# A change to a kernel

A Trainium2 kernel in raw Bass. Each change is traced through the code before it is run; then its result is given, and at the end why.

## The inputs

From the reference program:

~~~python
kernel_name = 'mk_seq_postln_d1_jaxref_r4_2e080e'
_drawn_inputs = setup_inputs
def setup_inputs(seed: int=0):
    np.random.seed(seed)
    _w = jnp.asarray
    def _L0_attn_setup():
        import jax, jax.numpy as jnp
        import numpy as np
        D_MODEL = 512
        N_HEADS = 16
        HEAD_DIM = D_MODEL // N_HEADS
        LN_EPS = 1e-06
        NEG_INF = float('-inf')
        def _layernorm_scale_only(x, scale):
            mean = jnp.mean(x, axis=-1, keepdims=True)
            var = jnp.var(x, axis=-1, keepdims=True)
            return (x - mean) * jax.lax.rsqrt(var + LN_EPS) * scale
        key = jax.random.key(seed)
        ks = jax.random.split(key, 4)
        B, S = (2, 512)
        x = jax.random.normal(ks[0], (B, S, D_MODEL), dtype=jnp.float32)
        Wqkv = jax.random.normal(ks[1], (D_MODEL, 3 * D_MODEL), dtype=jnp.float32) * 0.02
        q_ln_scale = jnp.ones((D_MODEL,), dtype=jnp.float32)
        k_ln_scale = jnp.ones((D_MODEL,), dtype=jnp.float32)
        out_W = jax.random.normal(ks[2], (D_MODEL, D_MODEL), dtype=jnp.float32) * 0.02
        return {'x': x, 'Wqkv': Wqkv, 'q_ln_scale': q_ln_scale, 'k_ln_scale': k_ln_scale, 'out_W': out_W}
    _L0_attn_in = _L0_attn_setup()
    def _L0_ffn_setup():
        import jax, jax.numpy as jnp
        import numpy as np
        ZERO_POINT = 128.0
        def _dequant(wq, scale):
            return (wq.astype(jnp.float32) - ZERO_POINT) * scale[:, None]
        key = jax.random.key(seed)
        ks = jax.random.split(key, 7)
        H, I = (512, 2048)
        B, S = (2, 512)
        hidden_state = jax.random.normal(ks[0], (B, S, H), dtype=jnp.float32)
        gate_w = jax.random.randint(ks[1], (I, H), 0, 64, dtype=jnp.int32)
        up_w = jax.random.randint(ks[2], (I, H), 0, 64, dtype=jnp.int32)
        down_w = jax.random.randint(ks[3], (H, I), 0, 64, dtype=jnp.int32)
        gate_scale = jax.random.uniform(ks[4], (I,), dtype=jnp.float32) * 0.02
        up_scale = jax.random.uniform(ks[5], (I,), dtype=jnp.float32) * 0.02
        down_scale = jax.random.uniform(ks[6], (H,), dtype=jnp.float32) * 0.02
        return {'hidden_state': hidden_state, 'gate_w': gate_w, 'gate_scale': gate_scale, 'up_w': up_w, 'up_scale': up_scale, 'down_w': down_w, 'down_scale': down_scale}
    _L0_ffn_in = _L0_ffn_setup()
    _d = {'L0_attn_x': _L0_attn_in['x'], 'L0_attn_Wqkv': _L0_attn_in['Wqkv'], 'L0_attn_q_ln_scale': _L0_attn_in['q_ln_scale'], 'L0_attn_k_ln_scale': _L0_attn_in['k_ln_scale'], 'L0_attn_out_W': _L0_attn_in['out_W'], 'L0_ffn_gate_w': _L0_ffn_in['gate_w'], 'L0_ffn_gate_scale': _L0_ffn_in['gate_scale'], 'L0_ffn_up_w': _L0_ffn_in['up_w'], 'L0_ffn_up_scale': _L0_ffn_in['up_scale'], 'L0_ffn_down_w': _L0_ffn_in['down_w'], 'L0_ffn_down_scale': _L0_ffn_in['down_scale']}
    _x0 = _d['L0_attn_x']
    _d['L0_attn_x'] = jax.random.normal(jax.random.fold_in(jax.random.key(seed), 1), (1, 4096, 512), dtype=_x0.dtype)
    del _x0
    return _d
def setup_inputs(seed=0):
    import zlib
    import numpy as np
    out = dict(_drawn_inputs(seed))
    spreads = {'L0_attn_q_ln_scale': (1.0, 0.6), 'L0_attn_k_ln_scale': (1.0, 0.6)}
    factors = {}
    for name, (base, spread) in spreads.items():
        noise = np.random.default_rng([zlib.crc32(name.encode()), seed]).standard_normal(out[name].shape)
        drawn = base * np.exp(spread * noise) if base else spread * noise
        out[name] = jnp.asarray(drawn.astype(out[name].dtype))
    for name, factor in factors.items():
        out[name] = (out[name] * factor).astype(out[name].dtype)
    return out
~~~

## The kernel

This version passes the check below. Parts that the changes do not touch are left out, as marked.

~~~python
from contextlib import ExitStack
import concourse.bass as bass
from concourse import mybir
F32 = mybir.dt.float32
F32R = mybir.dt.float32r
BF16 = mybir.dt.bfloat16
I32 = mybir.dt.int32
ALU = mybir.AluOpType
ACT = mybir.ActivationFunctionType
AX = mybir.AxisListType
P = 128
S = 4096
D = 512
HEADS = 16
HD = D // HEADS
INNER = 2048
CH = 512
NCH = S // CH
ST = CH // P
DC = D // P
HG = P // HD
NG = HEADS // HG
IC = INNER // P
# ... lines 24 to 27 left out
BOUND = 60.0
WHOLE = 4096.0
ROWS = 3 * HD + 2
# ... lines 31 to 36 left out
def project(nc, io, dr, keep):
    ACCS = 4
    NU, NJ = 3 * ST, 2 * DC
# ... lines 40 to 52 left out
    with ExitStack() as c:
        sb = lambda n, s, d=F32: c.enter_context(nc.sbuf_tensor(n, s, d))
        sem = lambda n: c.enter_context(nc.semaphore(n))
# ... lines 56 to 61 left out
        normed = sb("normed_qk", [P, 2, 2, ST, D])
# ... lines 63 to 66 left out
        ow_hi, ow_lo = keep["ow_hi"], keep["ow_lo"]
        v_out = sb("v_out", [P, 2, D])
        ident = sb("ident", [P, P])
# ... lines 70 to 77 left out
        mix = sb("mix", [P, DC])
        mix_root = sb("mix_root", [P, DC])
# ... lines 80 to 87 stand in the diff
        norms = [c.enter_context(nc.psum_tensor(f"norms_{n}", [P, 512], F32)) for n in "qk"]
        x_in = [sem(f"x_in{dc}") for dc in range(DC)]
# ... lines 90 to 98 left out
        turned = sem("turned")
        high_done = sem("high_done")
# ... lines 101 to 107 stand in the diff
        qk_normed = sem("qk_normed")
# ... lines 109 to 120 stand in the diff
        def _(sp):
            def load_x(n, dc):
                sp.dma_start(x_raw[:, dc, :], xs[dc][:, bass.ds(n * CH, CH)]).then_inc(x_in[dc], 16)
# ... lines 124 to 129 left out
            sp.dma_start(dr["shift"].rearrange("a h (u s) -> (a h u) s", u=4), zeros[:]).then_inc(zero_stored, 16)
# ... lines 131 to 134 left out
            def body(n, c, par, before, after, half):
# ... lines 136 to 139 left out
                for (st, m), jobs in plan(before, after):
                    if m == 2:
                        sp.wait_ge(v_taken, ST * n + st + 1)
                        sp.nop(nofuse=True)
                        sp.dma_start(dr["v"].rearrange("(t p) d -> t p d", p=P)[bass.ds(n * ST + st, 1)].rearrange("t p d -> (t p) d"),
                                     v_out[:, st % 2, :]).then_inc(v_stored[st % 2], 16)
                    for own, i in jobs:
                        o = n if own else c
                        sp.wait_ge(high_done, NJ * o + i + 1 + 2)
                        sp.nop(nofuse=True)
                        sp.wait_ge(low_done, NJ * o + i + 1 + 2)
                        sp.nop(nofuse=True)
                        g = i % DC
                        for part, to in ((part_hi, ("q_hi", "k_hi")), (part_lo, ("q_lo", "k_lo"))):
# ... lines 154 to 163 stand in the diff
            pool.wait_ge(fin_pool, 1)
            pool.affine_select(out=ident[:], in_=ident[:], compare_op=ALU.not_equal, fill=1.0, base=0,
# ... lines 166 to 171 left out
            with pool.Fori(0, NCH) as n:
                for st in range(ST):
                    root(n, st, 0)
# ... lines 175 to 182 stand in the diff
            pe.sem_inc(low_done, 2)
            def wait_bank(n, c, units, u):
# ... lines 185 to 194 left out
            def product(bank, par, st, m, dc):
                rows = slice(st * P, (st + 1) * P)
                for a, (x, w) in enumerate(((x_hi, w_hi), (x_hi, w_lo), (x_lo, w_hi))):
                    ins = pe.matmul(bank[:], x[:, par, dc, rows], w[:, dc, m * D:(m + 1) * D],
                                    start=dc == 0 and a == 0, stop=dc == DC - 1 and a == 2)
                return ins
            def unit(n, c, par, units, u):
# ... lines 202 to 205 left out
                for dc in range(DC):
                    ins = product(acc[u % ACCS], par, st, m, dc)
                ins.then_inc(acc_full, 1)
            def job(o, par, i):
# ... lines 210 to 212 left out
                for st in range(ST):
                    g = i % DC
                    ins = pe.transpose(turn[i % 2][:, st * P:(st + 1) * P], normed[:, par, i // DC, st, g * P:(g + 1) * P], ident[:])
# ... lines 216 to 223 left out
            def body(n, c, par, before, after, half):
# ... lines 225 to 227 left out
                for u, (_, jobs) in enumerate(steps):
                    if before or u >= 3:
                        unit(n, c, par, units, u)
                    elif u == 0:
                        for dc in range(DC):
                            pe.wait_ge(w_low_done, dc + 1)
                            pe.wait_ge(x_low, dc + 1)
                            for m in range(3):
                                ins = product(acc[m], par, 0, m, dc)
# ... lines 237 to 246 left out
                while due:
                    norm(*due.pop(0))
# ... lines 249 to 254 stand in the diff
                act.wait_ge(x_in[dc], 16 * n + 16)
                act.activation(x_hi[:, par, dc, :], x_raw[:, dc, :], ACT.Copy).then_inc(x_high, 1)
            for dc in range(DC):
                act.wait_ge(wqkv_in[dc], 16)
                act.activation(w_hi[:, dc, :], w_raw[:, dc, :], ACT.Copy).then_inc(w_high_done, 1)
                high_x(0, 0, dc)
            act.wait_ge(scales_ready, 2)
            act.sem_inc(norms_done, 2)
            def high(o, i):
                act.wait_ge(turned, NJ * o + i + 1)
# ... lines 265 to 290 left out
        def _(dve):
# ... lines 292 to 296 left out
            for h in range(HG):
                ins = dve.memset(select[h * HD:(h + 1) * HD, h:h + 1], 1.0)
# ... lines 299 to 360 left out
            dve.wait_ge(norms_read, 2 + 2 * NCH)
# ... lines 362 to 371 stand in the diff
    PB = 7
    RING = 3
    steps = [(ch, kb) for ch in range(NCH) for kb in range(ST * (ch + 1))]
    NS = len(steps)
    first = [steps.index((ch, 0)) for ch in range(NCH)]
# ... lines 377 to 388 left out
    WT = 3 * IC // NG
# ... lines 390 to 398 left out
    with ExitStack() as c:
        sb = lambda n, s, d=F32: c.enter_context(nc.sbuf_tensor(n, s, d))
        sem = lambda n: c.enter_context(nc.semaphore(n))
# ... lines 402 to 404 left out
        probs = sb("probs", [P, PB, HG, CH])
        total = sb("total", [P, 2, HG, CH])
        ones = sb("ones", [P, HD])
        ctx_out = sb("ctx_out", [P, 2, CH])
        sums_out = sb("sums_out", [P, 2, CH])
# ... lines 410 to 419 stand in the diff
        k_in = [sem(f"k_in{j}") for j in range(NCH)]
# ... lines 421 to 428 left out
        begun = sem("begun")
# ... lines 430 to 444 stand in the diff
        g_masked = sem("g_masked")
# ... lines 446 to 453 left out
        NU = len(units)
# ... lines 455 to 475 left out
        def store(eng, g, ch):
            eng.wait_ge(sums_taken, NCH * g + ch + 2)
            eng.nop(nofuse=True)
            eng.dma_start(dr["sums"].rearrange("n (g h) s -> n g h s", h=HG)[ch, bass.ds(g, 1), :, :]
                          .rearrange("g h s -> (g h) s"), sums_out[0:P:HD, ch % 2, :]).then_inc(ctx_stored[ch % 2], 16)
            eng.wait_ge(ctx_taken, NCH * g + ch + 2)
            eng.nop(nofuse=True)
            eng.dma_start(dr["ctx"].rearrange("(g r) s -> g r s", r=P)[bass.ds(g, 1), :, ch * CH:(ch + 1) * CH]
                          .rearrange("g r s -> (g r) s"), ctx_out[:, ch % 2, :]).then_inc(ctx_stored[ch % 2], 16)
# ... lines 485 to 491 stand in the diff
                    for j in range(NCH):
                        k_load(sp, g, j, g_in)
                    for ch in range(NCH):
                        done = [u for u, x in enumerate(units) if x[0] < ch]
# ... lines 496 to 506 left out
            def group(g, before):
# ... lines 508 to 523 left out
                def load_int(j):
                    sp.wait_ge(floated, WT * g + j + 1)
                    sp.nop(nofuse=True)
                    sp.dma_start(wq_int[:, j % 2, :], io["wq"][bass.ds(g * WT + j, 1)].rearrange("a p x -> (a p) x"))\
                      .then_inc(int_in[j % 2], 16)
                def store_float(j):
                    sp.wait_ge(floated, WT * g + j + 1 + 2)
# ... lines 531 to 538 stand in the diff
                load_int(1)
                for j in range(2, NCH):
                    load("kv", j)
                if before is not None:
                    store(sp, before, NCH - 1)
                for ch in range(2, NCH):
                    load("q", ch)
                    store(sp, g, ch - 2)
                    for j in tiles_after[ch - 1]:
# ... lines 548 to 561 stand in the diff
            with pool.If(general):
# ... lines 563 to 566 left out
                with pool.Fori(0, NG) as g:
# ... lines 568 to 579 left out
            def turn_float(g, j):
# ... lines 581 to 592 left out
                pool.tensor_tensor(whole[:], whole[:], wq_square[:], ALU.add).then_inc(whole_done, 1)
            with pool.Fori(0, NG) as g:
                for t in range(NS):
                    if diagonal(t):
                        pool.wait_ge(exped, 2 * NS * g + 2 * t + 2 + RING)
                        view = probs[:, t % PB, :, cut(t):cut(t) + P]
                        pool.nop(nofuse=True)
                        pool.affine_select(out=view, in_=view, compare_op=ALU.is_ge, fill=0.0, base=0,
                                           pattern=[[0, HG], [1, P]], channel_multiplier=-1).then_inc(masked, 1)
# ... lines 602 to 609 stand in the diff
            with pe.If(general):
                pe.wait_ge(ones_ready, 1 + NCH)
                pe.sem_inc(g_read, 2)
                with pe.Fori(0, NG) as g:
                    for u, (ch, h, qt, kc) in enumerate(units):
# ... lines 615 to 617 left out
                        pe.matmul(score[u % 2][:, 0, :], qstk[0:ROWS, 0, h, qt * P:(qt + 1) * P],
                                  kstk[0:ROWS, h, kc * CH:(kc + 1) * CH], start=True, stop=True).then_inc(g_scored, 1)
# ... lines 620 to 626 left out
            def scores(g, t):
# ... lines 628 to 633 left out
                for p in range(2):
                    u = 2 * t + p
                    pe.wait_ge(exped, 2 * NS * g + u + 1)
                    for i in range(2):
                        h = 2 * p + i
                        ins = pe.matmul(score[u % RING][:, i, cut(t):], kstk[0:ROWS, h, kb * P:(kb + 1) * P],
                                        qstk[0:ROWS, ch % 2, h, cut(t):], start=True, stop=True)
                    ins.then_inc(scored, 1)
            def weigh(g, t):
# ... lines 643 to 652 left out
                for h in range(HG):
                    ins = pe.matmul(ctx[h * HD:(h + 1) * HD, n0:], values[:, kb, h * HD:(h + 1) * HD],
                                    probs[:, t % PB, h, n0:], start=kb == 0, stop=end)
                if by_pe(t):
# ... lines 657 to 659 left out
                    for h in range(HG):
                        ins = pe.matmul(sums[h * HD:(h + 1) * HD, n0:], ones[:], probs[:, t % PB, h, n0:],
# ... lines 662 to 708 left out
        def _(dve):
# ... lines 710 to 715 left out
            with dve.If(general):
                with dve.Fori(0, NG) as g:
                    for u, (ch, h, qt, kc) in enumerate(units):
# ... lines 719 to 723 left out
                        else:
                            e = edges.index(u)
                            dve.wait_ge(g_masked, len(edges) * g + e + 1)
                            dve.tensor_reduce(g_part[:, kc:kc + 1], g_copy[:, e % 2, :], AX.X, ALU.max).then_inc(g_read, 1)
                            dve.wait_ge(g_read, NU * g + u + 1 + 2)
                            col = h * KB + ch * ST + qt
                            dve.tensor_reduce(g_max[:, col:col + 1], g_part[:, 0:ch + 1], AX.X, ALU.max).then_inc(g_top, 1)
                    dve.wait_ge(g_turned, g + 1)
                    dve.tensor_scalar(g_full, score[2][:, 0, 0:P], -1.0, None, ALU.mult).then_inc(g_ident, 1)
# ... lines 733 to 735 left out
                    dve.tensor_tensor(g_lo, g_full, g_hi.bitcast(F32), ALU.subtract).then_inc(g_split, 1)
# ... lines 737 to 742 stand in the diff
                dve.wait_ge(totaled, NCH * g + ch + 1 + 2)
                dve.wait_ge(ctx_stored[ch % 2], 32 * (NCH // 2) * g + 32 * (ch // 2) + 32)
                dve.tensor_copy(sums_out[:, ch % 2, :], sums[:]).then_inc(sums_taken, 1)
            with dve.Fori(0, NG) as g:
                for t in range(NS):
                    ch, kb = steps[t]
                    if not by_pe(t) and (kb or not ch):
# ... lines 750 to 759 left out
                            dve.tensor_tensor(into, probs[:, (t - 1) % PB, :, cut(t):], now, ALU.add).then_inc(added, 2)
# ... lines 761 to 775 stand in the diff
    full = [("ic", i) for i in range(9)] + [("o", 0), ("ic", 9), ("ic", 10), ("o", 1), ("ic", 11), ("ic", 12), ("ic", 13),
                                            ("t", 0), ("ic", 14), ("t", 1), ("ic", 15)]
    short = [x for x in full if x[0] == "ic"]
    head = [("o", 0), ("o", 1), ("t", 0), ("t", 1)]
    NJ, NHEAD = len(full), len(head)
    FREE = 2
    with ExitStack() as c:
        sb = lambda n, s, d=F32: c.enter_context(nc.sbuf_tensor(n, s, d))
        sem = lambda n: c.enter_context(nc.semaphore(n))
        wg = sb("wg_sb", [P, IC, D], F32R)
        wu = sb("wu_sb", [P, IC, D], F32R)
        wd = sb("wd_sb", [P, IC, D], F32R)
        ow_hi, ow_lo = keep["ow_hi"], keep["ow_lo"]
# ... lines 789 to 806 stand in the diff
        veps = sb("veps3", [P, 2, ST])
        rstd = sb("rstd3", [P, 2, ST])
        inv_in = y_raw
        sums_flat = hidden[:, 0, :]
        inv_flat = hidden[:, 1, :]
        slot = [[c.enter_context(nc.psum_tensor(f"slot{s}{b}", [P, CH], F32)) for b in range(2)] for s in range(2)]
        y = [c.enter_context(nc.psum_tensor(f"y{st}", [P, D], F32)) for st in range(ST)]
# ... lines 814 to 816 left out
        ident_ready = sem("ident_ready3")
# ... lines 818 to 826 stand in the diff
        c_ready = sem("c_ready")
        slot_full = sem("slot_full")
        slot_free = sem("slot_free")
        high_ready = sem("high_ready")
        gated = sem("gated")
        h_made = sem("h_made")
        h_high = sem("h_high")
        h_ready = sem("h_ready")
# ... lines 835 to 842 left out
        normed = [sem(f"normed{k}") for k in range(2)]
        block = c.enter_context(nc.Block())
        def start(n):
# ... lines 846 to 854 stand in the diff
        def inv_load(sp, n):
            for h in range(HG):
                sp.dma_start(inv_in[h * HD:(h + 1) * HD, :, :],
# ... lines 858 to 884 stand in the diff
            def store(n, par, st):
                sp.wait_ge(normed[1], ST * n + st + 1)
                sp.nop(nofuse=True)
                sp.dma_start(io["out"].rearrange("(m p) d -> m p d", p=P)[bass.ds(n * ST + st, 1)]
                             .rearrange("m p d -> (m p) d"), x1[:, par, st, :]).then_inc(out_stored[par], 16)
            def body(n, c, par, before, after, pairs):
                if after:
                    half_load(sp, n + 1, 0)
                    half_load(sp, n + 1, 1)
# ... lines 894 to 899 stand in the diff
                if before:
# ... lines 901 to 908 left out
        def _(pool):
# ... lines 910 to 927 left out
            for st in range(ST):
# ... lines 929 to 958 stand in the diff
                        pe.wait_ge(slot_free, t_end(n) + FREE)
                    if first_chunk:
                        pe.wait_ge(w_in[i], 48)
                    for q, w in enumerate((wg, wu)):
                        for dc in range(DC):
                            for a, x in enumerate((xt_hi, xt_lo)):
                                ins = pe.matmul(slot[pos % 2][q][:], v(w[:, i, dc * P:(dc + 1) * P]), v(x[:, par, dc, :]),
                                                start=dc == 0 and a == 0, stop=dc == DC - 1 and a == 1)
                    ins.then_inc(slot_full, 1)
                def down(n, i, first_chunk):
# ... lines 969 to 971 left out
                    for st in range(ST):
                        for a, x in enumerate((h_hi, h_lo)):
                            ins = pe.matmul(y[st][:], v(x[:, i % 2, st * P:(st + 1) * P]), v(wd[:, i, :]),
                                            start=i == 0 and a == 0, stop=i == IC - 1 and a == 1)
                    ins.then_inc(downed, 1)
                def body(n, c, par, before, after, pairs):
                    for pos, (kind, i) in enumerate(full if after else short):
                        j = start(n) + pos
                        if kind == "o":
                            project_out(j, pos, n + 1, i)
                        elif kind == "t":
                            transpose(j, pos, n + 1, 1 - par, i)
                        else:
                            gate_up(j, pos, n, par, i, not before)
                            if i:
# ... lines 987 to 999 stand in the diff
                program(lambda ap: ap)
        @block.scalar
        def _(act):
# ... lines 1003 to 1010 stand in the diff
                    if kind == "t":
                        high(j, pos, n + 1, 1 - par, i)
                    elif kind == "ic":
                        act.wait_ge(slot_full, j + 1)
                        act.wait_ge(h_ready, IC * n + i + 1)
                        act.activation(hidden[:, i % 2, :], slot[pos % 2][0][:], ACT.Silu,
                                       scale=gate_scale[:, i:i + 1]).then_inc(gated, 1)
# ... lines 1018 to 1023 stand in the diff
            dve.memset(minus_half[:], -0.5).then_inc(half_ready, 1)
            dve.sem_inc(half_used, 2)
# ... lines 1026 to 1044 stand in the diff
                dve.wait_ge(summed[k], at)
                dve.bn_stats(stats[:, k, :], rows).then_inc(measured[k], 1)
                dve.wait_ge(measured[k], at)
                dve.nop(nofuse=True)
# ... lines 1049 to 1051 left out
            def norm_end(k, n, par, st):
                rows = x1[:, par, st, :]
                dve.wait_ge(rooted[k], ST * n + st + 1)
                dve.tensor_scalar(rows, rows, mv[:, k, st, 0:1], rstd[:, k, st:st + 1], ALU.subtract, ALU.mult)\
                   .then_inc(normed[k], 1)
            def residual(j, pos, n, par, h, stored):
                dve.wait_ge(slot_full, j + 1)
                if h == 0:
                    dve.wait_ge(out_stored[par], stored)
                for q in range(HALF):
                    ins = dve.tensor_tensor(x1[:, par, h * HALF + q, :], slot[pos % 2][q][:], x_in[:, h, q, :], ALU.add)
                    ins.then_inc(summed[0], 1)
                dve.wait_ge(summed[0], ST * n + h * HALF + HALF)
                dve.sem_inc(slot_free, 1)
                dve.sem_inc(half_used, 1)
# ... lines 1067 to 1077 stand in the diff
                dve.wait_ge(gated, k)
                hid = hidden[:, i % 2, :]
                dve.scalar_tensor_tensor(hid, slot[pos % 2][1][:], up_scale[:, i:i + 1], hid, ALU.mult, ALU.mult)\
                   .then_inc(slot_free, 1)
                dve.wait_ge(slot_free, j + 1 + FREE)
# ... lines 1083 to 1095 left out
            def body(n, c, par, before, after, pairs):
                waiting = []
                for pos, (kind, i) in enumerate(full if after else short):
# ... lines 1099 to 1104 left out
                    else:
# ... lines 1106 to 1109 left out
                        if before and i == 0:
                            take_y(n - 1, 1 - par)
                        if before and 1 <= i <= ST:
                            add_y(n - 1, 1 - par, i - 1)
                            waiting = [(1, n - 1, 1 - par, i - 1)]
# ... lines 1115 to 1128 stand in the diff
            take_y(NCH - 1, 1)
            for st in range(ST):
                add_y(NCH - 1, 1, st)
                if st:
                    norm_end(1, NCH - 1, 1, st - 1)
            norm_end(1, NCH - 1, 1, ST - 1)
# ... lines 1135 to 1137 left out
def build(nc, io):
    def scratch(name, shape, dt):
        return nc.dram_tensor(name, shape, dt, kind="Internal").ap()
    dr = {
        "q_hi": scratch("q_hi", (D, S), F32), "q_lo": scratch("q_lo", (D, S), F32),
        "k_hi": scratch("k_hi", (D, S), F32), "k_lo": scratch("k_lo", (D, S), F32),
        "v": scratch("v_rows", (S, D), F32),
        "shift": scratch("shift", (2, HEADS, S), F32),
        "ctx": scratch("ctx", (D, S), F32),
        "sums": scratch("sums", (NCH, HEADS, CH), F32),
        "inverse": scratch("inverse", (NCH, HEADS, CH), F32),
# ... lines 1149 to 1157 stand in the diff
def kernel(**inputs):
    import numpy as np
    import concourse.bacc as bacc
    from concourse.bass_utils import run_bass_kernel_spmd
    x, wqkv, q_scale, k_scale, out_w, gate_w, gate_scale, up_w, up_scale, down_w, down_scale = (
# ... lines 1163 to 1182 left out
~~~

## The check

Each version is built for the chip and then run in the instruction-level simulator with its race detector on. The run must end, and the outputs must be finite and agree with the reference within bounds. A version can fail by a data race, a semaphore race, a deadlock, NaN or inf, wrong values, a read of memory that it has not written, or a refusal by the build. The simulator fills memory that was never written with NaN and refuses most reads of bytes that still belong to an earlier tile.

## Change 1, to the kernel above

~~~diff
--- before.py
+++ after.py
@@ -80,8 +80,8 @@
         norm_max = sb("norm_max", [P, 2, NCH])
         norm_top = sb("norm_top", [P, 2])
         check = sb("check", [P, 1])
-        check_all = sb("check_all", [P, 1])
-        flag_f = sb("flag_f", [P, 1])
+        check_top = sb("check_top", [1, 1])
+        flag_f = sb("flag_f", [1, 1])
         zeros = sb("zeros", [P, 2 * HEADS * S // P])
         turn = [c.enter_context(nc.psum_tensor(f"turn{i}", [P, 512], F32)) for i in range(2)]
         acc = [c.enter_context(nc.psum_tensor(f"acc{i}", [P, 512], F32)) for i in range(ACCS)]
@@ -101,7 +101,7 @@
         low_done = sem("low_done")
         acc_full = sem("acc_full")
         v_taken = sem("v_taken")
-        v_stored = [sem(f"v_stored{i}") for i in range(2)]
+        v_stored = keep["v_stored"]
         vstat = sem("vstat")
         var_ready = sem("var_ready")
         rstd_ready = sem("rstd_ready")
@@ -109,12 +109,12 @@
         sq_ready = sem("sq_ready")
         norms_done = sem("norms_done")
         norms_read = sem("norms_read")
-        parts_stored = [sem(f"parts_stored{i}") for i in range(4)]
-        zero_stored = sem("zero_stored")
+        parts_stored, zero_stored = keep["parts_stored"], keep["zero_stored"]
         ow_in = sem("ow_in")
         ow_high = sem("ow_high")
         fin = sem("fin")
         fin_pool = sem("fin_pool")
+        check_turned = sem("check_turned")
         block = c.enter_context(nc.Block())
         xs = io["x_t"].rearrange("(c p) s -> c p s", p=P)
         @block.sync
@@ -154,10 +154,6 @@
                             sp.dma_start(dr[to[i // DC]][g * P:(g + 1) * P, bass.ds(o * CH, CH)], part[:, i % 4, :].bitcast(F32))\
                                .then_inc(parts_stored[i % 4], 16)
             over_chunks(sp, body)
-            sp.wait_ge(zero_stored, 16)
-            for s_, k in ((parts_stored, 32 + 64 * NCH), (v_stored, 16 + 32 * NCH)):
-                for one in s_:
-                    sp.wait_ge(one, k)
         @block.gpsimd
         def _(pool):
             pool.memset(ident[:], 0.0).then_inc(fin_pool, 1)
@@ -175,8 +171,6 @@
                     root(n, st, 1)
             pool.wait_ge(ow_high, 1)
             pool.tensor_tensor(ow_lo[:], ow_raw[:], ow_hi[:].bitcast(F32), ALU.subtract).then_inc(fin_pool, 1)
-            pool.wait_ge(fin, 2)
-            pool.partition_all_reduce(check_all[:], check[:], P, bass.bass_isa.ReduceOp.max).then_inc(fin_pool, 1)
         @block.tensor
         def _(pe):
             pe.sem_inc(high_done, 2)
@@ -249,6 +243,10 @@
             pe.wait_ge(ident_ready, 1)
             pe.wait_ge(dconst, 3)
             over_chunks(pe, body)
+            pe.wait_ge(high_done, NJ * NCH + 2)
+            pe.wait_ge(low_done, NJ * NCH + 2)
+            pe.wait_ge(fin, 2)
+            pe.transpose(turn[0][0:1, 0:P], check[:], ident[:]).then_inc(check_turned, 1)
         @block.scalar
         def _(act):
             def high_x(n, par, dc):
@@ -362,10 +360,12 @@
             dve.tensor_reduce(norm_top[:], norm_max[:], AX.X, ALU.max).then_inc(fin, 1)
             dve.wait_ge(fin, 1)
             dve.tensor_tensor(check[:], norm_top[:, 0:1], norm_top[:, 1:2], ALU.mult).then_inc(fin, 1)
-            dve.wait_ge(fin_pool, 3)
-            dve.tensor_scalar(flag_f[:], check_all[:], BOUND * BOUND, None, ALU.is_gt).then_inc(fin, 1)
+            dve.wait_ge(check_turned, 1)
+            dve.tensor_reduce(check_top[:], turn[0][0:1, 0:P], AX.X, ALU.max).then_inc(fin, 1)
             dve.wait_ge(fin, 3)
-            dve.tensor_copy(keep["flags"][:, 0:1], flag_f[:]).then_inc(fin, 1)
+            dve.tensor_scalar(flag_f[:], check_top[:], BOUND * BOUND, None, ALU.is_gt).then_inc(fin, 1)
+            dve.wait_ge(fin, 4)
+            dve.tensor_copy(keep["flags"][0:1, 0:1], flag_f[:]).then_inc(fin, 1)
 def attend(nc, io, dr, keep):
     LAG = 2
     T_LAG = LAG + 2
@@ -410,10 +410,10 @@
         wq_int = sb("wq_int", [P, 2, D], I32)
         wq_f = sb("wq_f", [P, 2, D])
         wq_square = sb("wq_square", [P, D])
-        whole = sb("whole", [P, D])
-        check = sb("check_w", [P, 1])
-        check_all = sb("check_w_all", [P, 1])
-        flag_f = sb("flag_wide", [P, 1])
+        whole = keep["whole"]
+        FLAT = HG * CH // P
+        flat = sb("flat", [P, FLAT])
+        flat_inv = sb("flat_inv", [P, FLAT])
         score = [c.enter_context(nc.psum_tensor(f"score{i}", [P, 2, CH], F32)) for i in range(RING)]
         ctx = c.enter_context(nc.psum_tensor("ctx_acc", [P, CH], F32))
         sums = c.enter_context(nc.psum_tensor("sums_acc", [P, CH], F32))
@@ -430,15 +430,16 @@
         totaled = sem("totaled")
         ctx_taken = sem("ctx_taken")
         sums_taken = sem("sums_taken")
-        ctx_stored = [sem(f"ctx_stored{b}") for b in range(2)]
+        ctx_stored = keep["ctx_stored"]
+        flat_in = sem("flat_in")
+        inverted = sem("inverted")
+        inverse_stored = sem("inverse_stored")
         int_in = [sem(f"int_in{b}") for b in range(2)]
         floated = sem("floated")
         wq_squared = sem("wq_squared")
         whole_done = sem("whole_done")
         wq_stored = [sem(f"wq_stored{b}") for b in range(2)]
         whole_zero = sem("whole_zero")
-        checked = sem("checked")
-        checked_all = sem("checked_all")
         g_in = sem("g_in")
         g_scored = sem("g_scored")
         g_copied = sem("g_copied")
@@ -485,7 +486,14 @@
         @block.sync
         def _(sp):
             general = sp.value_load(keep["flags"][0:1, 0:1], min_val=0, max_val=1)
+            def stored(chunks):
+                for one in keep["parts_stored"]:
+                    sp.wait_ge(one, 32 + 64 * chunks)
+                for one in keep["v_stored"]:
+                    sp.wait_ge(one, 16 + 32 * chunks)
+            sp.wait_ge(keep["zero_stored"], 16)
             with sp.If(general):
+                stored(NCH)
                 with sp.Fori(0, NG) as g:
                     sp.wait_ge(g_split, g + 1)
                     sp.nop(nofuse=True)
@@ -531,8 +539,12 @@
                     sp.nop(nofuse=True)
                     sp.dma_start(dr["wq"][bass.ds(g * WT + j, 1)].rearrange("a p x -> (a p) x"), wq_f[:, j % 2, :])\
                       .then_inc(wq_stored[j % 2], 16)
+                if before is None:
+                    stored(1)
                 load("q", 0)
                 load("kv", 0)
+                if before is None:
+                    stored(NCH)
                 load("kv", 1)
                 load("q", 1)
                 load_int(0)
@@ -548,14 +560,22 @@
                         store_float(j)
                         if j + 2 < WT:
                             load_int(j + 2)
+                sp.wait_ge(ctx_stored[0], 32 * (NCH // 2) * g + 64)
+                sp.nop(nofuse=True)
+                sp.dma_start(flat[:], dr["sums"].rearrange("n (g h) (u s) -> n g h u s", h=HG, s=FLAT)[0, bass.ds(g, 1)]
+                             .rearrange("g h u s -> (g h u) s")).then_inc(flat_in, 16)
                 store(sp, g, NCH - 2)
+                sp.wait_ge(inverted, g + 1)
+                sp.nop(nofuse=True)
+                sp.dma_start(dr["inverse"].rearrange("n (g h) (u s) -> n g h u s", h=HG, s=FLAT)[0, bass.ds(g, 1)]
+                             .rearrange("g h u s -> (g h u) s"), flat_inv[:]).then_inc(inverse_stored, 16)
             group(0, None)
             with sp.Fori(0, NG - 1) as i:
                 group(i + 1, i)
             store(sp, NG - 1, NCH - 1)
             for b in range(2):
-                sp.wait_ge(ctx_stored[b], 32 * (NCH // 2) * NG + 32)
                 sp.wait_ge(wq_stored[b], 16 * (WT // 2) * NG + 16)
+            sp.wait_ge(inverse_stored, 16 * NG + 16)
         @block.gpsimd
         def _(pool):
             general = pool.value_load(keep["flags"][0:1, 0:1], min_val=0, max_val=1)
@@ -602,8 +622,6 @@
                     if t in last and last.index(t) in tiles_after:
                         for j in tiles_after[last.index(t)]:
                             turn_float(g, j)
-            pool.wait_ge(checked, 1)
-            pool.partition_all_reduce(check_all[:], check[:], P, bass.bass_isa.ReduceOp.max).then_inc(checked_all, 1)
         @block.tensor
         def _(pe):
             general = pe.value_load(keep["flags"][0:1, 0:1], min_val=0, max_val=1)
@@ -737,6 +755,7 @@
             dve.sem_inc(added, A_CREDIT)
             dve.sem_inc(ctx_taken, 1)
             dve.sem_inc(sums_taken, 1)
+            dve.sem_inc(inverse_stored, 16)
             for b in range(2):
                 dve.sem_inc(ctx_stored[b], 32)
             def take_sums(g, ch):
@@ -761,15 +780,13 @@
                         else:
                             dve.wait_ge(totaled, NCH * g + ch + 1)
                             dve.tensor_copy(total[:, 0, :, 0:P], probs[:, t % PB, :, 0:P]).then_inc(begun, 1)
+                    if t == first[NCH - 1] + 2 * ST:
+                        dve.wait_ge(flat_in, 16 * g + 16)
+                        dve.wait_ge(inverse_stored, 16 * g + 16)
+                        dve.reciprocal(flat_inv[:], flat[:]).then_inc(inverted, 1)
                     if t - T_LAG - 1 in last:
                         take_sums(g, last.index(t - T_LAG - 1))
                 take_sums(g, NCH - 1)
-            dve.wait_ge(whole_done, WT * NG + 2)
-            dve.tensor_reduce(check[:], whole[:], AX.X, ALU.max).then_inc(checked, 1)
-            dve.wait_ge(checked_all, 1)
-            dve.tensor_scalar(flag_f[:], check_all[:], WHOLE * WHOLE, None, ALU.is_gt).then_inc(checked, 1)
-            dve.wait_ge(checked, 2)
-            dve.tensor_copy(keep["flags"][:, 1:2], flag_f[:]).then_inc(checked, 1)
 def finish(nc, io, dr, keep):
     HALF = 2
     HC = HALF * P
@@ -789,18 +806,20 @@
         xt_hi = sb("xt_hi", [P, 2, DC, CH], F32R)
         xt_lo = sb("xt_lo", [P, 2, DC, CH], F32R)
         x1 = sb("x1", [P, 2, ST, D])
-        ctx_in = sb("ctx_in", [P, 2, NG, HC])
         x_in = sb("x_res", [P, 2, HALF, D])
-        cp_hi = sb("cp_hi", [P, NG, HC], F32R)
-        cp_lo = sb("cp_lo", [P, NG, HC], F32R)
+        cp_hi = sb("cp_hi", [P, 2, NG, HC], F32R)
+        cp_lo = sb("cp_lo", [P, 2, NG, HC], F32R)
         hidden = sb("hidden", [P, 2, CH])
         h_hi = sb("h_hi", [P, 2, CH], F32R)
         h_lo = sb("h_lo", [P, 2, CH], F32R)
         y_raw = sb("y_raw", [P, ST, D])
-        down_scale = sb("down_scale_sb", [P, D])
+        down_scale = keep["whole"]
         gate_scale = sb("gate_scale_sb", [P, IC])
         up_scale = sb("up_scale_sb", [P, IC])
         ident = sb("ident3", [P, P])
+        check = sb("check3", [P, 1])
+        check_top = sb("check_top3", [1, 1])
+        flag_f = sb("flag_f3", [1, 1])
         minus_half = sb("minus_half3", [P, 1])
         stats = sb("stats3", [P, 2, 6])
         mv = sb("mv3", [P, 2, ST, 2])
@@ -818,9 +837,11 @@
         half_ready = sem("half_ready")
         half_in = [sem(f"half_in{h}") for h in range(2)]
         half_used = sem("half_used")
-        sums_in = [sem(f"sums_in{k}") for k in range(2)]
+        sums_in = sem("sums_in")
         inv_done = sem("inv_done")
-        inv_stored = [sem(f"inv_stored{k}") for k in range(2)]
+        inv_stored = sem("inv_stored")
+        checked = sem("checked")
+        check_turned = sem("check_turned3")
         inv_ready = sem("inv_ready")
         c_scaled = sem("c_scaled")
         c_high = sem("c_high")
@@ -846,9 +867,13 @@
             return NHEAD + NJ * n
         def t_end(n):
             return NHEAD if isinstance(n, int) and n == 0 else start(n - 1) + full.index(("t", 1)) + 1
+        def tile_of(xt, par, st):
+            return xt[:, par, :, st * P:(st + 1) * P]
+        def chunks_of(bank):
+            return bank[:].rearrange("p (c r) -> p c r", c=DC)
         def half_load(sp, n, h):
             sp.wait_ge(half_used, HALF * n + h + 1)
-            sp.dma_start(ctx_in[:, h, :, :], dr["ctx"].rearrange("(g r) s -> r g s", r=P)[:, :, bass.ds(n * CH + h * HC, HC)])\
+            sp.dma_start(cp_lo[:, h, :, :].bitcast(F32), dr["ctx"].rearrange("(g r) s -> r g s", r=P)[:, :, bass.ds(n * CH + h * HC, HC)])\
               .then_inc(half_in[h], 16)
             sp.dma_start(x_in[:, h, :, :], io["x"].rearrange("(m t p) d -> m p t d", t=HALF, p=P)[bass.ds(n * 2 + h, 1)]
                          .rearrange("m p t d -> (m p) t d")).then_inc(half_in[h], 16)
@@ -858,27 +883,26 @@
                              dr["inverse"].rearrange("n (g h) s -> n h g s", h=HG)[bass.ds(n, 1), h, :, :]
                              .to_broadcast([HD, NG, CH])).then_inc(inv_ready, 16)
         FLAT = CH * HEADS // P
-        flat_parts = ((0, FLAT), (FLAT, FLAT * NCH))
+        REST = slice(0, FLAT * (NCH - 1))
+        def flat_rest(name):
+            return dr[name].rearrange("n h (u s) -> (h u) n s", s=FLAT)[:, 1:, :]
         @block.sync
         def _(sp):
-            for k, (a, b) in enumerate(flat_parts):
-                sp.dma_start(sums_flat[:, a:b].rearrange("p (n s) -> p n s", s=FLAT),
-                             dr["sums"].rearrange("n h (u s) -> (h u) n s", s=FLAT)[:, a // FLAT:b // FLAT, :]).then_inc(sums_in[k], 16)
+            inv_load(sp, 0)
             half_load(sp, 0, 0)
+            half_load(sp, 0, 1)
+            for b in range(2):
+                sp.wait_ge(keep["ctx_stored"][b], 32 * (NCH // 2) * NG + 32)
+            sp.dma_start(sums_flat[:, REST].rearrange("p (n s) -> p n s", s=FLAT), flat_rest("sums")).then_inc(sums_in, 16)
             sp.dma_start(gate_scale[:], io["gate_scale"]).then_inc(small_in, 16)
             sp.dma_start(up_scale[:], io["up_scale"]).then_inc(small_in, 16)
+            sp.wait_ge(checked, 1)
             sp.dma_start(down_scale[:], io["down_scale"].rearrange("(a h) -> a h", a=1).to_broadcast([P, D])).then_inc(small_in, 16)
-            for k, (a, b) in enumerate(flat_parts):
-                sp.wait_ge(inv_done, k + 1)
-                sp.dma_start(dr["inverse"].rearrange("n h (u s) -> (h u) n s", s=FLAT)[:, a // FLAT:b // FLAT, :],
-                             inv_flat[:, a:b].rearrange("p (n s) -> p n s", s=FLAT)).then_inc(inv_stored[k], 16)
-            sp.wait_ge(inv_stored[0], 16)
-            inv_load(sp, 0)
-            half_load(sp, 0, 1)
-            sp.wait_ge(inv_stored[1], 16)
             for i in range(2):
                 for k, to in enumerate((wg, wu, wd)):
                     sp.dma_start(to[:, i, :].bitcast(F32), dr["wq"][3 * i + k]).then_inc(w_in[i], 16)
+            sp.wait_ge(inv_done, 1)
+            sp.dma_start(flat_rest("inverse"), inv_flat[:, REST].rearrange("p (n s) -> p n s", s=FLAT)).then_inc(inv_stored, 16)
             for i in range(2, IC):
                 for k, to in enumerate((wg, wu, wd)):
                     sp.dma_start(to[:, i, :].bitcast(F32), dr["wq"][3 * i + k]).then_inc(w_in[i], 16)
@@ -894,6 +918,7 @@
                     if before:
                         sp.wait_ge(summed[1], ST * n)
                     else:
+                        sp.wait_ge(inv_stored, 16)
                         sp.wait_ge(c_ready, HALF)
                     sp.nop(nofuse=True)
                     inv_load(sp, n + 1)
@@ -929,30 +954,30 @@
                 root(1, NCH - 1, st)
         @block.tensor
         def _(pe):
-            wide = pe.value_load(keep["flags"][0:1, 1:2], min_val=0, max_val=1)
             pe.sem_inc(slot_free, FREE)
             pe.wait_ge(ident_ready, 1)
+            pe.wait_ge(checked, 1)
+            pe.transpose(y[0][0:1, 0:P], check[:], ident[:]).then_inc(check_turned, 1)
+            def project_out(j, pos, n, h):
+                pe.wait_ge(slot_free, j + 1)
+                pe.wait_ge(c_ready, HALF * n + h + 1)
+                for q in range(HALF):
+                    first = True
+                    for g in range(NG):
+                        for a, w in ((cp_hi, ow_hi), (cp_hi, ow_lo), (cp_lo, ow_hi)):
+                            ins = pe.matmul(slot[pos % 2][q][:], a[:, h, g, q * P:(q + 1) * P], w[:, g, :],
+                                            start=first, stop=g == NG - 1 and a is cp_lo)
+                            first = False
+                ins.then_inc(slot_full, 1)
+            def transpose(j, pos, n, par, p):
+                pe.wait_ge(slot_free, j + 1)
+                pe.wait_ge(normed[0], ST * n + HALF * p + HALF)
+                for q in range(HALF):
+                    for dc in range(DC):
+                        ins = pe.transpose(slot[pos % 2][q][:, dc * P:(dc + 1) * P],
+                                           x1[:, par, HALF * p + q, dc * P:(dc + 1) * P], ident[:])
+                ins.then_inc(slot_full, 1)
             def program(v):
-                def project_out(j, pos, n, h):
-                    pe.wait_ge(slot_free, j + 1)
-                    pe.wait_ge(c_ready, HALF * n + h + 1)
-                    for q in range(HALF):
-                        first = True
-                        for g in range(NG):
-                            for a, w in ((cp_hi, ow_hi), (cp_hi, ow_lo), (cp_lo, ow_hi)):
-                                ins = pe.matmul(slot[pos % 2][q][:], a[:, g, q * P:(q + 1) * P], w[:, g, :],
-                                                start=first, stop=g == NG - 1 and a is cp_lo)
-                                first = False
-                    ins.then_inc(slot_full, 1)
-                def transpose(j, pos, n, par, p):
-                    pe.wait_ge(slot_free, j + 1)
-                    pe.wait_ge(normed[0], ST * n + ST)
-                    for q in range(2):
-                        dc = 2 * p + q
-                        for st in range(ST):
-                            ins = pe.transpose(slot[pos % 2][q][:, st * P:(st + 1) * P],
-                                               x1[:, par, st, dc * P:(dc + 1) * P], ident[:])
-                    ins.then_inc(slot_full, 1)
                 def gate_up(j, pos, n, par, i, first_chunk):
                     pe.wait_ge(slot_free, j + 1)
                     if i == 0:
@@ -987,13 +1012,15 @@
                                 down(n, i - 1, not before)
                             elif before:
                                 down(n - 1, IC - 1, False)
-                for pos, (kind, i) in enumerate(head):
-                    if kind == "o":
-                        project_out(pos, pos, 0, i)
-                    else:
-                        transpose(pos, pos, 0, 0, i)
                 over_chunks(pe, body)
                 down(NCH - 1, IC - 1, False)
+            for pos, (kind, i) in enumerate(head):
+                if kind == "o":
+                    project_out(pos, pos, 0, i)
+                else:
+                    transpose(pos, pos, 0, 0, i)
+            pe.wait_ge(checked, 4)
+            wide = pe.value_load(keep["flags"][0:1, 1:2], min_val=0, max_val=1)
             with pe.If(wide):
                 program(lambda ap: ap.bitcast(F32))
             with pe.Else():
@@ -1003,8 +1030,8 @@
             act.wait_ge(small_in, 48)
             def high(j, pos, n, par, p):
                 act.wait_ge(slot_full, j + 1)
-                for q in range(2):
-                    act.activation(xt_hi[:, par, 2 * p + q, :], slot[pos % 2][q][:], ACT.Copy).then_inc(high_ready, 1)
+                for q in range(HALF):
+                    act.activation(tile_of(xt_hi, par, HALF * p + q), chunks_of(slot[pos % 2][q]), ACT.Copy).then_inc(high_ready, 1)
             def body(n, c, par, before, after, pairs):
                 for pos, (kind, i) in enumerate(full if after else short):
                     j = start(n) + pos
@@ -1018,6 +1045,7 @@
             for pos, (kind, i) in enumerate(head):
                 if kind == "t":
                     high(pos, pos, 0, 0, i)
+            act.wait_ge(inv_stored, 16)
             over_chunks(act, body)
         @block.vector
         def _(dve):
@@ -1026,19 +1054,24 @@
             dve.sem_inc(h_ready, 2)
             for b in range(2):
                 dve.sem_inc(out_stored[b], 16 * ST)
-            for k, (a, b) in enumerate(flat_parts):
-                dve.wait_ge(sums_in[k], 16)
-                dve.reciprocal(inv_flat[:, a:b], sums_flat[:, a:b]).then_inc(inv_done, 1)
+            dve.tensor_reduce(check[:], keep["whole"][:], AX.X, ALU.max).then_inc(checked, 1)
+            dve.wait_ge(check_turned, 1)
+            dve.tensor_reduce(check_top[:], y[0][0:1, 0:P], AX.X, ALU.max).then_inc(checked, 1)
+            dve.wait_ge(checked, 2)
+            dve.tensor_scalar(flag_f[:], check_top[:], WHOLE * WHOLE, None, ALU.is_gt).then_inc(checked, 1)
+            dve.wait_ge(checked, 3)
+            dve.tensor_copy(keep["flags"][0:1, 1:2], flag_f[:]).then_inc(checked, 1)
             def context(n, h):
                 k = HALF * n + h
                 dve.wait_ge(half_in[h], 32 * n + 32)
                 if h == 0:
                     dve.wait_ge(inv_ready, 16 * HG * n + 16 * HG)
-                dve.tensor_tensor(ctx_in[:, h, :, :], ctx_in[:, h, :, :], inv_in[:, :, h * HC:(h + 1) * HC], ALU.mult).then_inc(c_scaled, 1)
+                scaled = inv_in[:, :, h * HC:(h + 1) * HC]
+                dve.tensor_tensor(scaled, cp_lo[:, h, :, :].bitcast(F32), scaled, ALU.mult).then_inc(c_scaled, 1)
                 dve.wait_ge(c_scaled, k + 1)
-                dve.tensor_copy(cp_hi[:], ctx_in[:, h, :, :]).then_inc(c_high, 1)
+                dve.tensor_copy(cp_hi[:, h, :, :], scaled).then_inc(c_high, 1)
                 dve.wait_ge(c_high, k + 1)
-                dve.tensor_tensor(cp_lo[:], ctx_in[:, h, :, :], cp_hi[:].bitcast(F32), ALU.subtract).then_inc(c_ready, 1)
+                dve.tensor_tensor(cp_lo[:, h, :, :], scaled, cp_hi[:, h, :, :].bitcast(F32), ALU.subtract).then_inc(c_ready, 1)
             def norm_begin(k, n, par, st, eps):
                 rows = x1[:, par, st, :]
                 at = ST * n + st + 1
@@ -1067,11 +1100,11 @@
                 for q in range(HALF):
                     norm_begin(0, n, par, h * HALF + q, LN_EPS)
             def low(j, pos, n, par, p):
-                for q in range(2):
-                    dc = 2 * p + q
-                    dve.wait_ge(high_ready, DC * n + dc + 1)
-                    ins = dve.tensor_tensor(xt_lo[:, par, dc, :], slot[pos % 2][q][:], xt_hi[:, par, dc, :].bitcast(F32),
-                                            ALU.subtract)
+                for q in range(HALF):
+                    st = HALF * p + q
+                    dve.wait_ge(high_ready, ST * n + st + 1)
+                    ins = dve.tensor_tensor(tile_of(xt_lo, par, st), chunks_of(slot[pos % 2][q]),
+                                            tile_of(xt_hi, par, st).bitcast(F32), ALU.subtract)
                 ins.then_inc(slot_free, 1)
             def make_hidden(j, pos, n, i):
                 k = IC * n + i + 1
@@ -1115,14 +1148,15 @@
                         if after and i in (7, 9):
                             context(n + 1, i // 9)
             context(0, 0)
+            context(0, 1)
             for pos, (kind, i) in enumerate(head):
                 if kind == "o":
                     residual(pos, pos, 0, 0, i, 16 * ST)
                     if i == 0:
-                        context(0, 1)
-                    else:
-                        for st in range(ST):
-                            norm_end(0, 0, 0, st)
+                        dve.wait_ge(sums_in, 16)
+                        dve.reciprocal(inv_flat[:, REST], sums_flat[:, REST]).then_inc(inv_done, 1)
+                    for q in range(HALF):
+                        norm_end(0, 0, 0, i * HALF + q)
                 else:
                     low(pos, pos, 0, 0, i)
             over_chunks(dve, body)
@@ -1149,9 +1183,14 @@
         "wq": scratch("wq_float", (3 * IC, P, D), F32),
     }
     with ExitStack() as c:
-        keep = {"flags": c.enter_context(nc.sbuf_tensor("flags", [P, 2], I32)),
-                "ow_hi": c.enter_context(nc.sbuf_tensor("ow_hi", [P, NG, D], F32R)),
-                "ow_lo": c.enter_context(nc.sbuf_tensor("ow_lo", [P, NG, D], F32R))}
+        sb = lambda n, s, d: c.enter_context(nc.sbuf_tensor(n, s, d))
+        sem = lambda n: c.enter_context(nc.semaphore(n))
+        keep = {
+            "flags": sb("flags", [P, 2], I32), "ow_hi": sb("ow_hi", [P, NG, D], F32R), "ow_lo": sb("ow_lo", [P, NG, D], F32R),
+            "whole": sb("whole", [P, D], F32),
+            "parts_stored": [sem(f"parts_stored{i}") for i in range(4)], "v_stored": [sem(f"v_stored{i}") for i in range(2)],
+            "zero_stored": sem("zero_stored"), "ctx_stored": [sem(f"ctx_stored{b}") for b in range(2)],
+        }
         project(nc, io, dr, keep)
         attend(nc, io, dr, keep)
         finish(nc, io, dr, keep)
~~~

### Trace

1. Hunks in order.
- project buffers: `check_all` goes; `check_top` and `flag_f` become [1,1].
- project semaphores: `v_stored`, `parts_stored`, `zero_stored` move to `keep`; `check_turned` is new.
- project sync: the closing waits on those stores are removed.
- project gpsimd/PE/DVE: the all-reduce becomes a PE transpose into `turn[0][0:1,0:P]` plus a DVE reduce.
- attend: `whole` goes to `keep`; `flat`, `flat_inv` and three semaphores are new; `stored(1)`/`stored(NCH)` gate loads; chunk 0's inverse is made per group; the closing `ctx_stored` wait and the wide check leave.
- finish: `ctx_in` is dropped, `cp_hi`/`cp_lo` are doubled, `down_scale` aliases `whole`, the check uses bank `y[0]`, the startup is reordered, transposes go by row tile, and PE's `If(wide)` moves after the head.
- build: `keep` grows.

2. Project check. PE waits `high_done` and `low_done` at NJ*NCH+2 = 66. Both carry a credit of 2, so all 64 jobs have been read out of `turn`. It then waits `fin` 2, when `check` is written. The [128,1] input and the identity give [1,128] F32 in PSUM, legal for TensorE. DVE runs `fin` 3, `fin` 4, then the flag copy. `fin_pool` 3 has no waiter left. `value_load` reads only [0:1,0:1], which is written. Nothing wrong here.

3. DRAM ordering under `stored`. Each chunk has 8 jobs over 4 slots, so 2 jobs x 2 DMAs x 16 = 64 per slot, above a credit of 32. For v: 4 tiles over 2 slots, 32 per chunk, above 16. `stored(1)` = 96 and 48. Could a later chunk's partial increments fill it? Slot reuse should wait for earlier stores; those writer waits are left out. `load("q", 0)` and `load("kv", 0)` touch chunk 0; chunk 1 comes after `stored(NCH)`. The general branch calls `stored(NCH)` first, and `zero_stored` is waited before both. DRAM is ordered.

4. SBUF side of the removed waits. The project stores read `part_hi`, `part_lo`, `v_out` in SBUF. Formerly SP ended project only after they had landed. Now project's `ExitStack` gives these bytes back while chunk 7's last DMAs may still read them. Does anything in attend write there before `stored(NCH)`? Nothing printed says that a Block's end waits for DMAs, and the Trainium skill's DMA page says that only the full completion semaphore tells that a DMA has finished; the same queue orders nothing.

5. Addresses, relative to the end of `keep` and assuming stacked allocation in code order. In attend, lines 402 to 404 are left out. By use they should be `qstk` (2*4*512*4 = 16 KiB), `kstk` (4*4096*4 = 64 KiB), `values` (16 KiB): 96. Then `probs` is 7*8 = 56, to 152; `total` is 152 to 168 with its half 0 at 152 to 160; then `ones`, `ctx_out`, `sums_out` to about 176.
In project, lines 56 to 61 are left out. By use they are three x buffers (8+16+16) and three w buffers (72): 112. `normed` is 2*2*4*512*4 = 32 KiB, to 144. Lines 63 to 66 are left out and should hold the two part buffers, 8 KiB each (`part[:, i % 4, :]`), beside `ow_raw`. If the parts come first they occupy 144 to 160, so `part_lo` lies on `total` half 0. If `ow_raw` comes first they occupy 152 to 168, also over it.

6. When is `total` half 0 first written? DVE at ch 0, kb 0 runs `dve.tensor_copy(total[:, 0, :, 0:P], probs[:, t % PB, :, 0:P])`, and the adds for t = 1 to 3 follow. These need `exped` for steps 0 to 3, hence only `q` 0 and `kv` 0, which SP issues after `stored(1)`. Steps t >= 4 need chunk 1, thus `stored(NCH)`. So the copy at t = 0 has behind it chunk 0's stores and not chunk 7's. Under the assumed layout, a DMA read of `part_lo` for chunk 7 and the DVE write are unordered. In time the load, score and exp take some microseconds, so actual overlap may not happen; the ordering is nevertheless absent. The omitted allocations keep this from being certain.

7. `v_out` and `zeros` lie higher, near `ctx_out` and `wq_int`. `take_sums(g, 0)` comes at t = 3+5 = 8, past chunk 1's loads, and `load_int(0)` follows `stored(NCH)`. These are ordered.

8. Inverse of chunk 0. For g = 0 SP waits `ctx_stored[0]` >= 64: credit 32 plus the two stores of ch 0. For g = 3 it is 448 = 32+3*128+32. `flat` has 4*32 = 128 rows of 16, and h stride 512 = 32*16 merges. DVE at `first[7]+8` waits `flat_in` 16g+16; SP needs `take_sums(g, 5)` before that and none later. `store(NCH-2)` needs ch 6, taken at `first[7]+4`, before it. No cycle. `flat` is reloaded after `inverted` g+1, and `flat_inv` is guarded by `inverse_stored`, credit 16, final 80.

9. The attend-to-finish handover has the same form. `ctx_out`/`sums_out`, 168 to 176, may still be read. In finish, wg, wu, wd take 96, xt 128, `x1` 144, `x_in` 152, `cp_hi` 160, `cp_lo` 168, `hidden` 172, `h_hi` 176, `h_lo` 180, `y_raw` 188. The early writes hit `y_raw`, `cp_lo`, `x_in`, `cp_hi`: clear of 168 to 176. `hidden` is loaded after SP's `ctx_stored` waits, and `sums_in` and `small_in` carry that order on. Chunk 0's ctx was confirmed by step 8's wait, its inverse by `inverse_stored`.

10. Finish check. DVE reduces `whole` (`checked` 1), SP only then loads `down_scale` over it. PE transposes into `y[0]`, DVE reads, and PE waits `checked` 4 before `value_load` and before any `down`. The y bank is safe.

11. Context. `half_load` waits `half_used` 1 and 2 against credit 2; for chunk 1, h 0 it needs 3, given by residual 0 after `slot_full`, so PE has read `cp_*[0]`. The product goes in place to `inv_in`, then `cp_hi`, then `cp_lo`, each behind a semaphore. `inv_load(1)` waits `c_ready` 2 and `inv_stored`.

12. Row-tile transposes. The bank viewed [P,4,128] matches `tile_of` [P,4,128], and `high_ready` still gains 4 per chunk. In the head, transpose 0 waits `normed` 2, which DVE reaches after residual 0; `slot_free` 3 comes from residual 0. The reciprocal waits `sums_in`, SP's `inv_done` follows, and ACT waits `inv_stored` before writing `hidden`. Pool's `root` lines are left out; per tile they would serve this order.

13. Weighing: values, counts, deadlock and legality close. What stays open is the early SBUF reuse: `total` half 0 written behind only `stored(1)` while chunk 7's part stores have no ordered completion. The forecast is a data race, with moderate doubt from the unseen allocations and the Block's end.

Verdict before the run: it fails with a data race (chance of passing: 46 in 100).

### Result

The version passed the check.

## Why change 1 passed

A near version failed with a data race:

~~~text
RaceCondition: Single-core race (core 0)
WRITE(hidden) without proper synchronization with prior op READ(hidden) that updates inv_stored to 16, but this WRITE only waited on inv_stored >= 0. The prior op is SDMA packets on HWDGE queue of SP (qSPDynamicHW) engines 0,1,2,3,4,5,6,7,8,9,10,11,12,13,14,15 (#642 on engine 0).
Prior Instruction I-16572 :  SP DMACopy wait:S[inv_done]>=1 out=[dt.float32@inverse_set+8192:[[64, 128], [8192, 7], [1, 64]]] in=[dt.float32@hidden_set+512:[[1024, 128], [64, 7], [1, 64]]] queue=qSPDynamicHW mode=Copy oob_is_err=True cce_op=AluOpType.bypass single_packet=False ant_dge_precooked=True  update:S[inv_stored]+=16
[cut]
~~~

From that version to this one:

~~~diff
--- before.py
+++ after.py
@@ -1046,4 +1046,5 @@
                 if kind == "t":
                     high(pos, pos, 0, 0, i)
+            act.wait_ge(inv_stored, 16)
             over_chunks(act, body)
         @block.vector
@@ -1159,5 +1160,4 @@
                 else:
                     low(pos, pos, 0, 0, i)
-            dve.wait_ge(inv_stored, 16)
             over_chunks(dve, body)
             take_y(NCH - 1, 1)
~~~

The easiest place to break is `hidden`, which serves as scratch at the start of `finish`: `inv_flat = hidden[:, 1, :]`. SP's DMA stores its first 448 columns to `inverse` and raises `inv_stored`. ACT's first Silu with `i` = 1 overwrites that half.

ACT's other waits do not cover the store. `h_ready` needs 2, which is the opening `dve.sem_inc(h_ready, 2)`. `slot_full` needs 6, from a `gate_up` whose `slot_free` need of 6 is met by credit 2 plus four head releases. Its weights, `w_in[1]`, are queued before the store.

The line that holds is `act.wait_ge(inv_stored, 16)` before ACT's `over_chunks`. The near version put the wait on DVE instead, after the head. ACT could reach the write without DVE passing it. The message says so: the prior op is the DMACopy reading `hidden_set+512`, which is that half, and the WRITE "only waited on inv_stored >= 0". It does not print the writer's instruction; the Silu is likely. DVE needs no own wait, since its `hid` access follows `gated` from ACT.

The rule: a compute write over bytes that an SP DMA reads must have that DMA's completion behind it, on the writer's own chain of waits, or the full completion of a later SP DMA that uses the same engines.

On a chip. No chip run of this version is shown, and a pass in the simulator leaves that open.

The trace in hindsight. Step 4 went wrong with "the same queue orders nothing", and steps 6 and 13 rest on it. The DMA page denies order for writes, but says that within one queue of one SDMA engine a later descriptor's completion guarantees that an earlier one has finished reading. The chunk 7 part stores only read SBUF. They and the attend loads are issued by SP, so a load that uses the same engines and is waited for in full lies behind those reads. The copy into `total` needs `exped`, hence the `q` 0 load and the k part of the `kv` 0 load. This likely closes step 6; the load shapes are not printed, so all 16 engines are not confirmed. Step 5's overlap was also guessed, and no run shows it.

The near fault fits: no load queued after the inverse store stood before ACT's write.

Step 12 named the ACT wait in passing, without asking what else could order the Silu. Step 9 spoke only of the loads into `hidden`.

To carry over. When a buffer doubles as a DMA source and a later compute output, check that the engine which writes it first has the store's completion in its own chain of waits. For reuse after a store, use the DMA page's distinction between finished reading and finished writing.
